# A change to a kernel

A Trainium2 kernel in raw Bass. Each change is traced through the code before it is run; then its result is given, and at the end why.

## The inputs

From the reference program:

~~~python
kernel_name = 'mk_audio_tower_d4_tok_audfeat512_r4_7ce488'
~~~

The reference program's inputs, by name, type and shape:

~~~text
x: float32 [4, 750, 128]
L0_tok_weight: float32 [128, 384]
L0_tok_bias: float32 [128]
L0_attn_expand: float32 [128, 544]
L0_attn_project: float32 [256, 128]
L0_attn_position_bias_mult: float32 []
L0_ffn_gfc1_w: float32 [128, 128]
L0_ffn_gfc1_b: float32 [128]
L0_ffn_gfc2_w: float32 [8, 128]
L0_ffn_gfc2_b: float32 [8]
L0_ffn_W1: float32 [512, 128]
L0_ffn_b1: float32 [512]
L0_ffn_W2: float32 [128, 512]
L0_ffn_b2: float32 [128]
L0_ffn_ln_g: float32 [128]
L0_ffn_ln_b: float32 [128]
L0_ffn_tv_W1: float32 [8, 512, 128]
L0_ffn_tv_b1: float32 [8, 512]
L0_ffn_tv_W2: float32 [8, 128, 512]
L0_ffn_tv_b2: float32 [8, 128]
L0_ffn_tv_ln_g: float32 [8, 128]
L0_ffn_tv_ln_b: float32 [8, 128]
L1_attn_Wq: float32 [128, 128]
L1_attn_bq: float32 [128]
L1_attn_Wk: float32 [128, 128]
L1_attn_bk: float32 [128]
L1_attn_Wv: float32 [128, 128]
L1_attn_bv: float32 [128]
L1_attn_Wo: float32 [128, 128]
L1_attn_bo: float32 [128]
L1_ffn_gate_Wk: float32 [128, 128]
L1_ffn_gate_bk: float32 [128]
L1_ffn_expert_queries: float32 [8, 128]
L1_ffn_Wqkv: float32 [8, 384, 128]
L1_ffn_bqkv: float32 [8, 384]
L1_ffn_Wo: float32 [8, 128, 128]
L1_ffn_bo: float32 [8, 128]
L1_ffn_g1: float32 [8, 128]
L1_ffn_be1: float32 [8, 128]
L1_ffn_W1: float32 [8, 512, 128]
L1_ffn_bf1: float32 [8, 512]
L1_ffn_W2: float32 [8, 128, 512]
L1_ffn_bf2: float32 [8, 128]
L1_ffn_g2: float32 [8, 128]
L1_ffn_be2: float32 [8, 128]
L2_attn_Wq: float32 [128, 128]
L2_attn_Wk: float32 [128, 128]
L2_attn_Wv: float32 [128, 128]
L2_attn_W1: float32 [16, 256]
L2_attn_b1: float32 [16]
L2_attn_W2: float32 [1, 16]
L2_attn_b2: float32 [1]
L2_ffn_attn_w: float32 [128, 1]
L2_ffn_attn_b: float32 [1]
L2_ffn_gate_w: float32 [128, 8]
L2_ffn_gate_b: float32 [8]
L2_ffn_w1: float32 [8, 128, 512]
L2_ffn_b1: float32 [8, 512]
L2_ffn_w2: float32 [8, 512, 128]
L2_ffn_b2: float32 [8, 128]
L3_attn_Wq: float32 [1024, 128]
L3_attn_Wk: float32 [1024, 128]
L3_attn_Wv: float32 [1024, 128]
L3_attn_Wo: float32 [128, 1024]
L3_ffn_gate_w: float32 [128, 8]
L3_ffn_gate_b: float32 [8]
L3_ffn_w1: float32 [8, 128, 256]
L3_ffn_b1: float32 [8, 256]
L3_ffn_w2: float32 [8, 256, 128]
L3_ffn_b2: float32 [8, 128]
~~~

## The kernel

This version passes the check below. Parts that the changes do not touch are left out, as marked.

~~~python
from contextlib import ExitStack, contextmanager
# ... lines 2 to 8 stand in the diff
XY = mybir.AxisListType.XY
B, T_IN, D = 4, 750, 128
CONTEXT = 3
T = T_IN - CONTEXT + 1
P = 128
NT = (T + P - 1) // P
TP = NT * P
H0 = 3 * P
HALVES = ((0, H0), (H0, T))
E = 8
QK0 = 16
HD = D // E
F = 512
FT = F // P
F3 = 256
WINDOW = 128
PAD = WINDOW // 2
TPAD = TP + 2 * PAD
# ... lines 27 to 35 stand in the diff
W4_UP, W4_DOWN, W4_BIAS, W4_END = 0, 256, 512, 514
CONST = [
    ("ident", P), ("ones", P), ("onehot8", 8), ("rank8", 8),
# ... lines 39 to 42 left out
    ("rope_cos", T), ("rope_sin", T), ("v1", P), ("o1", P), ("band", 2 * P),
    ("gate_k", P), ("gate_kb", 1), ("queries", 8),
    ("q2", P), ("k2", P), ("v2", P), ("hq2", P), ("hk2", P), ("b1_2", 1), ("w2_2", 1),
# ... lines 46 to 53 stand in the diff
    for name, width in parts:
        out[name] = (at, width)
        at += width
    return out, at
CONST_AT, CONST_END = offsets(CONST)
ROWS_AT, ROWS_END = offsets(ROWS)
SEMAPHORES = [
    "loop_entered", "consts_loaded", "decay_ready", "setup_done", "x_loaded", "x_free", "h_free", "h_stored", "wts_free", "wts_loaded0", "wts_loaded1",
    "operand_ready",
    "feat_ready", "feat_done",
    "tok_ready", "tok_done_v", "tok_done_a",
    "turned0", "turned1", "copied0", "copied1",
# ... lines 66 to 71 stand in the diff
class Tally:
    def __init__(self, engine, per_turn):
        self.engine, self.per_turn, self.n, self.loops = engine, per_turn, {}, []
    def now(self, name):
        value = self.n.get(name, 0)
        for register, loop in self.loops:
            per = self.per_turn.get((self.engine, loop, name), 0)
            if per:
                value = register * per + value
        return value
    def take(self, name, count=1):
        self.n[name] = self.n.get(name, 0) + count
        return self.now(name)
    @contextmanager
    def loop(self, eng, name, turns, entered):
        before = dict(self.n)
        eng.sem_inc(entered, 1)
        with eng.Fori(0, turns) as i:
            self.loops.append((i, name))
            yield i
            self.loops.pop()
        for key, n in list(self.n.items()):
            per = n - before.get(key, 0)
            self.per_turn[(self.engine, name, key)] = per
            self.n[key] = before.get(key, 0) + turns * per
def key_tiles(n):
    return list(range((n + P - 1) // P))
class Attention:
    def __init__(self, units, keys, scale, mask=None, additive=False):
        self.units, self.keys, self.scale, self.mask, self.additive = units, keys, scale, mask, additive
def causal_keys(tile):
# ... lines 103 to 111 stand in the diff
    with ExitStack() as ctx:
        def sb(name, shape, dt=F32):
            return ctx.enter_context(nc.sbuf_tensor(name, shape, dt))
        S = {name: ctx.enter_context(nc.semaphore(name)) for name in SEMAPHORES}
        ps = ctx.enter_context(nc.psum_tensor("ps", [P, 8, 512], F32))
# ... lines 117 to 119 left out
        wts = sb("wts", [P, 2, W1_END])
        wrow = sb("wrow", [P, 2, 7 * P])
        xT = sb("xT", [P, TP + CONTEXT - 1])
        h = sb("h", [P, NT, D])
        xn = sb("xn", [P, NT, D])
        x1 = sb("x1", [P, NT, D])
        y = sb("y", [P, NT, D])
        att = sb("att", [P, NT, D])
        xnT = sb("xnT", [P, TPAD])
# ... lines 129 to 135 stand in the diff
        probs = sb("probs", [P, 2, TP])
        probsT = sb("probsT", [P, 6, P])
# ... lines 138 to 148 left out
        rtotal = sb("rtotal", [P, 2])
        half_sum = sb("half_sum", [P, 2])
# ... lines 151 to 156 stand in the diff
        lnb = sb("lnb", [P, P])
        pool_w = sb("pool_w", [P, P])
# ... lines 159 to 161 left out
        pick = sb("pick", [P, NT, 8])
        cand = sb("cand", [P, NT, 8])
# ... lines 164 to 169 stand in the diff
        def R(name):
            at, width = ROWS_AT[name]
            return rows[:, at:at + width]
        ident, ones = C("ident"), C("ones")
        xT_ = xnT[:, PAD:PAD + TP]
        onerow = const[0:1, CONST_AT["ones"][0]:CONST_AT["ones"][0] + P]
        def row(ap):
            return ap[0:1]
        def tile_of(ap, t):
            return ap[:, t * P:(t + 1) * P]
        def flat(ap):
            return ap[:, :, :].rearrange("p t d -> p (t d)")
        def wrow_of(k, r):
# ... lines 183 to 188 stand in the diff
            n = spec.keys(u)
            if spec.mask == "band":
                return C("band")
            at = CONST_AT[spec.mask][0] + (NT - 1 - u % NT) * P
# ... lines 193 to 195 left out
        def _(sp):
            n = Tally("sync", per_turn)
# ... lines 198 to 203 stand in the diff
                sp.dma_start(wts[:, k, 0:src.shape[2]], src[at, :, :]).then_inc(S[f"wts_loaded{k}"], 16)
# ... lines 205 to 214 stand in the diff
                            load(src, srow, pair * 2 + k, k)
                sp.wait_ge(S["wts_free"], n.now("wts_free") + 2)
# ... lines 217 to 219 left out
                sp.dma_start(A["out"][b, full:T, :], h[0:T - full, NT - 1, :]).then_inc(S["h_stored"], 16)
                sp.wait_ge(S["h_stored"], n.take("h_stored", 32))
                sp.sem_inc(S["h_free"], 1)
        @block.gpsimd
        def _(pool):
# ... lines 225 to 227 left out
            def power(times):
                for _ in range(times):
                    pool.wait_ge(S["var_ready"], n.take("var_ready"))
# ... lines 231 to 239 stand in the diff
            def turn(src):
                pe.wait_ge(S["operand_ready"], n.take("operand_ready"))
                for half in range(2):
                    for t in range(3):
                        mm = pe.transpose(ps[:, 4 + half, t * P:(t + 1) * P], src[:, 3 * half + t, :], ident)
                    mm.then_inc(S[f"turned{half}"], 1)
                for half in range(2):
                    pe.wait_ge(S[f"copied{half}"], n.take(f"copied{half}"))
            def feat(blocks, rhs):
                base = n.now("feat_done")
                i = 0
                for w in blocks:
                    m = w.shape[1]
                    for lo, hi in HALVES:
                        if i >= 4:
                            pe.wait_ge(S["feat_done"], base + (i - 3))
                        pe.matmul(ps[0:m, i % 4, 0:hi - lo], w, rhs[:, lo:hi], start=True, stop=True)\
                            .then_inc(S["feat_ready"], 1)
                        i += 1
                pe.wait_ge(S["feat_done"], n.take("feat_done", i))
            def tok(tiles, products, done, width=D):
                base = n.now(done)
                for t in range(tiles):
                    if t >= 4:
                        pe.wait_ge(S[done], base + (t - 3))
                    terms = products(t)
                    for i, (lhs, rhs) in enumerate(terms):
                        mm = pe.matmul(ps[:, 4 + t % 4, 0:width], lhs, rhs, start=(i == 0), stop=(i == len(terms) - 1))
                    mm.then_inc(S["tok_ready"], 1)
                pe.wait_ge(S[done], n.take(done, tiles))
            def attention(spec, query, key, value, dv):
                def scores(u):
                    keys = spec.keys(u)
                    width = keys if keys <= 512 else keys // 2
                    parts = range(keys // width)
                    for a in parts:
                        mm = pe.matmul(ps[:, 2 * (u % 2) + a, 0:width], query(u), key(u)[:, a * width:(a + 1) * width],
# ... lines 277 to 286 left out
                    else:
                        mm.then_inc(S["scores_ready"], 1)
                def spread_out(u):
                    pe.wait_ge(S["probs_ready"], n.take("probs_ready"))
                    tiles = key_tiles(spec.keys(u))
                    for half in range(2):
                        for j in tiles[3 * half:3 * half + 3]:
                            mm = pe.transpose(ps[:, 4 + half, (j % 3) * P:(j % 3 + 1) * P],
                                              probs[:, u % 2, j * P:(j + 1) * P], ident)
                        if tiles[3 * half:]:
                            mm.then_inc(S[f"turned{half}"], 1)
                def weigh(u):
                    tiles = key_tiles(spec.keys(u))
                    for j in tiles:
                        if j % 3 == 0:
                            pe.wait_ge(S[f"copied{j // 3}"], n.take(f"copied{j // 3}"))
                        mm = pe.matmul(ps[:, 6 + u % 2, 0:dv], probsT[:, j, :], value(u, j),
                                       start=(j == 0), stop=(j == len(tiles) - 1))
                    mm.then_inc(S["heads_ready"], 1)
                scores(0)
                scores(1)
                for u in range(spec.units):
                    spread_out(u)
# ... lines 310 to 315 stand in the diff
                tw = C("tok_w")
                tok(NT, lambda t: [(onerow, row(R("tok_b")))] +
                    [(xT[:, t * P + i:(t + 1) * P + i], tw[:, i * P:(i + 1) * P]) for i in range(CONTEXT)], "tok_done_v")
# ... lines 319 to 331 left out
                pe.matmul(ps[:, 4, 0:8], spread[:, :], C("gfc2"), start=True, stop=True).then_inc(S["tok_ready"], 1)
# ... lines 333 to 339 left out
                tok(NT + 1, lambda t: [(vrow[:, t * P:(t + 1) * P], row(R("bv1"))), (tile_of(xnT, t), C("v1"))],
                    "tok_done_v")
                pe.wait_ge(S["operand_ready"], n.take("operand_ready"))
                attention(LAYER1, lambda u: tile_of(QT[:, 0, :], u), lambda u: keyT[:, u * P:(u + 2) * P],
                          lambda u, j: V[:, u + j, :], D)
                turn(att)
                tok(NT, lambda t: [(onerow, row(R("bo1"))), (tile_of(attT, t), C("o1"))], "tok_done_v")
# ... lines 347 to 372 stand in the diff
                feat([C("hq2")], QT[:, 0, :])
                feat([C("hk2")], KT[:, 0, :])
# ... lines 375 to 380 left out
                pe.matmul(ps[:, 4, 0:8], spread[:, :], C("gate_w2"), start=True, stop=True).then_inc(S["tok_ready"], 1)
                pe.wait_ge(S["tok_done_v"], n.take("tok_done_v"))
                with n.loop(pe, "l2", E // 2, S["loop_entered"]):
                    for k in range(2):
                        w = wts[:, k, :]
                        pe.wait_ge(S[f"wts_loaded{k}"], n.take(f"wts_loaded{k}", 32))
# ... lines 387 to 391 left out
                with n.loop(pe, "l3", E // 2, S["loop_entered"]):
                    for k in range(2):
                        w = wts[:, k, :]
                        pe.wait_ge(S[f"wts_loaded{k}"], n.take(f"wts_loaded{k}", 16))
                        feat([w[:, W3_Q:W3_Q + P], w[:, W3_K:W3_K + P]], xT_)
                        tok(NT, lambda t: [(tile_of(xT_, t), w[:, W3_V:W3_V + P])], "tok_done_v")
# ... lines 398 to 400 left out
                        tok(NT, lambda t: [(tile_of(attT, t), w[:, W3_O:W3_O + P])], "tok_done_v")
                turn(xn)
                tok(NT, lambda t: [(onerow, row(R("gate_b3"))), (tile_of(xT_, t), C("gate_w3"))], "tok_done_v", 8)
                with n.loop(pe, "l4", E // 2, S["loop_entered"]):
                    for k in range(2):
                        w = wts[:, k, :]
                        pe.wait_ge(S[f"wts_loaded{k}"], n.take(f"wts_loaded{k}", 32))
# ... lines 408 to 412 left out
        def _(act):
            n = Tally("scalar", per_turn)
            def turned(dst):
                act.wait_ge(S["turned1"], n.take("turned1"))
                act.activation(dst[:, H0:T], ps[:, 5, 0:T - H0], ACT.Copy).then_inc(S["copied1"], 1)
            def feat(blocks):
                i = 0
                for func, dst, opts in blocks:
                    for half, (lo, hi) in enumerate(HALVES):
                        act.wait_ge(S["feat_ready"], n.take("feat_ready"))
                        more = {"accum_out": half_sum[:, half:half + 1]} if "sums" in opts else {}
                        act.activation(dst[:, lo:hi], ps[0:dst.shape[0], i % 4, 0:hi - lo], func,
                                       bias=opts.get("bias", 0.0), **more).then_inc(S["feat_done"], 1)
                        i += 1
            def gelu_rows(dst):
                for t in range(NT):
                    act.wait_ge(S["tok_ready"], n.take("tok_ready"))
                    act.activation(dst[:, t, :], ps[:, 4 + t % 4, 0:D], ACT.Gelu).then_inc(S["tok_done_a"], 1)
            def attention(spec):
# ... lines 432 to 438 left out
                def exponentials(u):
                    act.wait_ge(S["max_ready"], n.take("max_ready"))
                    keys = spec.keys(u)
                    src = masked[:, u % 2, 0:keys] if spec.mask else scores_ap(u, keys)
                    dst = probs[:, u % 2, 0:keys] if spec.mask else cut(probs[:, u % 2, 0:keys], keys)
                    act.activation(dst, src, ACT.Exp, bias=neg_top[:, u % 2:u % 2 + 1],
                                   scale=1.0 if spec.mask else spec.scale,
# ... lines 446 to 464 left out
                            tanh_layer(u + 2)
                        exponentials(u + 2)
# ... lines 467 to 473 stand in the diff
                turned(xT_)
                feat([(ACT.Copy, QT[0:QK0, 0, :], {}), (ACT.Copy, KT[0:QK0, 0, :], {}),
                      (ACT.Copy, hid[:, 0, :], {}), (ACT.Gelu, hid[:, 1, :], {})])
                for t in range(NT):
                    act.wait_ge(S["tok_ready"], n.take("tok_ready"))
                    act.activation(y[:, t, :], ps[:, 4 + t % 4, P:2 * P], ACT.Gelu)
                    act.activation(V[:, t, :], ps[:, 4 + t % 4, 0:P], ACT.Copy).then_inc(S["tok_done_a"], 1)
# ... lines 481 to 493 left out
                turned(attT)
                n.take("tok_ready", NT)
                turned(xT_)
# ... lines 497 to 514 stand in the diff
                feat([(ACT.Identity, hid[:, 3, :], {"bias": C("b1_2")})])
                feat([(ACT.Copy, hid[:, 2, :], {})])
                attention(LAYER2)
# ... lines 518 to 546 left out
        def _(v):
            n = Tally("vector", per_turn)
            def over(ap, tiles, width):
                return ap.unsqueeze(1).to_broadcast([P, tiles, width])
            def ready():
                v.drain().then_inc(S["operand_ready"], 1)
            def norm(src, dst):
                for t in range(NT):
                    v.bn_stats(stats[:, t, :], src[:, t, :])
                v.drain()
                for t in range(NT):
                    v.bn_aggr(mv[:, t, :], stats[:, t, :])
                v.drain()
                v.tensor_scalar(var[:, :], mv[:, :, 1], EPS, None, ALU.add).then_inc(S["var_ready"], 1)
                v.wait_ge(S["rstd_ready"], n.take("rstd_ready"))
                for t in range(NT):
                    v.tensor_scalar(dst[:, t, :], src[:, t, :], mv[:, t, 0:1], rstd[:, t:t + 1],
                                    ALU.subtract, ALU.mult)
                v.drain()
            def turned(dst):
                v.wait_ge(S["turned0"], n.take("turned0"))
                v.tensor_copy(dst[:, 0:H0], ps[:, 4, 0:H0]).then_inc(S["copied0"], 1)
            def tok(tiles, use, done=True):
                for t in range(tiles):
                    v.wait_ge(S["tok_ready"], n.take("tok_ready"))
                    use(t, ps[:, 4 + t % 4, :]).then_inc(S["tok_done_v"], 1)
            def keep_values(t, product):
# ... lines 574 to 576 left out
            def attention(spec, dst):
                def peak(u):
# ... lines 579 to 589 left out
                        v.tensor_scalar(top[:, i:i + 1], top[:, i:i + 1], R("b2_2"), None, ALU.add)
                        v.drain()
                        v.tensor_tensor(neg_top[:, i:i + 1], R("b2_2"), top[:, i:i + 1], ALU.subtract)\
                            .then_inc(S["max_ready"], 1)
                    else:
                        v.tensor_scalar(neg_top[:, i:i + 1], top[:, i:i + 1], -1.0 if spec.mask else -spec.scale,
                                        None, ALU.mult).then_inc(S["max_ready"], 1)
                def copy_half(u):
                    tiles = min(3, len(key_tiles(spec.keys(u))))
                    v.wait_ge(S["turned0"], n.take("turned0"))
                    v.tensor_copy(flat(probsT[:, 0:tiles, :]), ps[:, 4, 0:tiles * P]).then_inc(S["copied0"], 1)
                def divide(u):
                    v.reciprocal(rtotal[:, u % 2:u % 2 + 1], total[:, u % 4:u % 4 + 1])
                    v.drain()
                    v.wait_ge(S["heads_ready"], n.take("heads_ready"))
# ... lines 605 to 614 left out
            def gating(tiles, over_all):
# ... lines 616 to 635 left out
                step(v.tensor_tensor(L2, L, wide(M), ALU.subtract).then_inc(S["logits_ready"], 1))
# ... lines 637 to 646 left out
                step(v.tensor_tensor(PK, PK, CD, ALU.add))
                step(v.tensor_tensor(EX, EX, PK, ALU.mult))
                over_sum(gates[:, :, 0:tiles].rearrange("p e t -> p t e"), EX, EX, 1e-9 if over_all else 0.0)
# ... lines 650 to 664 stand in the diff
                    v.drain()
                    if e:
# ... lines 667 to 672 stand in the diff
            v.sem_inc(S["x_free"], 1)
            v.sem_inc(S["wts_free"], 2)
            with n.loop(v, "batch", B, S["loop_entered"]):
# ... lines 676 to 682 left out
                v.wait_ge(S["feat_done"], n.take("feat_done", 8))
                v.tensor_tensor(hid[:, 2, 0:T], hid[:, 0, 0:T], hid[:, 1, 0:T], ALU.mult)
                n.take("tok_ready", NT)
                v.wait_ge(S["tok_done_a"], n.take("tok_done_a", NT))
# ... lines 687 to 698 left out
                v.wait_ge(S["feat_done"], n.take("feat_done", 2))
# ... lines 700 to 703 left out
                v.wait_ge(S["tok_ready"], n.take("tok_ready"))
                v.tensor_tensor(g8[:, :], ps[:, 4, 0:8], R("gfc2_b"), ALU.add)
# ... lines 706 to 725 left out
                v.tensor_tensor(flat(h), flat(h), flat(y), ALU.add)
                v.drain()
                norm(h, xn)
# ... lines 729 to 734 stand in the diff
                    v.drain()
                    v.tensor_tensor(dst, masked[:, 0, 0:T], masked[:, 1, 0:T], ALU.add)
# ... lines 737 to 746 left out
                turned(xT_)
                n.take("feat_done", 2)
                tok(NT, lambda t, product: v.tensor_scalar(lg[:, t, :], product[:, 0:8], float(D) ** -0.5, None,
# ... lines 750 to 786 stand in the diff
                n.take("feat_done", 4)
                tok(NT, keep_values)
                v.wait_ge(S["feat_done"], n.take("feat_done", 4))
# ... lines 790 to 794 left out
                v.tensor_reduce(hqb[:, :], pairs, X, ALU.add).then_inc(S["query_part_ready"], 1)
# ... lines 796 to 802 left out
                v.wait_ge(S["feat_done"], n.take("feat_done", 2))
                v.tensor_reduce(pooled[:, 0:1], hid[:, 0, 0:T], X, ALU.max)
                v.drain()
                v.tensor_scalar(pooled[:, 0:1], pooled[:, 0:1], R("pool_b"), None, ALU.add)
                v.drain()
                v.tensor_tensor(pooled[:, 1:2], R("pool_b"), pooled[:, 0:1], ALU.subtract)\
# ... lines 809 to 819 left out
                tok(1, lambda t, product: v.tensor_tensor(lg[:, 0, :], product[:, 0:8], R("gate_b2"), ALU.add))
                v.drain()
                gating(1, True)
                with n.loop(v, "l2", E // 2, S["loop_entered"]) as pair:
                    for k in range(2):
# ... lines 825 to 827 left out
                        v.wait_ge(S["tok_done_a"], n.take("tok_done_a", NT))
                        v.scalar_tensor_tensor(flat(h), flat((y, x1)[k]), gcol[:, 0:1], flat(h), ALU.mult, ALU.add)
                        v.drain().then_inc(S["wts_free"], 1)
# ... lines 831 to 833 left out
                with n.loop(v, "l3", E // 2, S["loop_entered"]):
                    for k in range(2):
# ... lines 836 to 841 left out
                        v.drain().then_inc(S["wts_free"], 1)
# ... lines 843 to 848 left out
                with n.loop(v, "l4", E // 2, S["loop_entered"]) as pair:
                    for k in range(2):
# ... lines 851 to 854 left out
                        v.drain().then_inc(S["wts_free"], 1)
def _layout(a):
# ... lines 857 to 860 left out
    def columns(b, tiles):
        return b.reshape(tiles, P).T
# ... lines 863 to 874 left out
    const = {
# ... lines 876 to 898 left out
        "hq2": np.tile(a["L2_attn_W1"][:, :D].T, (1, 8)), "hk2": np.tile(a["L2_attn_W1"][:, D:].T, (1, 8)),
        "b1_2": np.tile(a["L2_attn_b1"], 8)[:, None], "w2_2": np.tile(a["L2_attn_W2"][0], 8)[:, None],
        "pool_w": a["L2_ffn_attn_w"], "gate_w2": a["L2_ffn_gate_w"], "gate_w3": a["L3_ffn_gate_w"],
    }
# ... lines 903 to 924 stand in the diff
        "const": np.concatenate([const[name].reshape(P, width) for name, width in CONST], 1),
# ... lines 926 to 931 stand in the diff
                                        columns(a["L2_ffn_b1"][e], FT)], 1) for e in range(E)]),
        "l2_rows": a["L2_ffn_b2"],
        "l3": np.stack([np.concatenate([a[f"L3_attn_W{c}"][e * D:(e + 1) * D].T for c in "qkv"] +
# ... lines 935 to 954 left out
~~~

## The check

Each version is built for the chip and then run in the instruction-level simulator with its race detector on. The run must end, and the outputs must be finite and agree with the reference within bounds. A version can fail by a data race, a semaphore race, a deadlock, NaN or inf, wrong values, a read of memory that it has not written, or a refusal by the build. The simulator fills memory that was never written with NaN and refuses most reads of bytes that still belong to an earlier tile.

## Change 1, to the kernel above

~~~diff
--- before.py
+++ after.py
@@ -2,7 +2,7 @@
 import concourse.bass as bass
 from concourse import mybir
 F32 = mybir.dt.float32
-I32 = mybir.dt.int32
+BF16 = mybir.dt.bfloat16
 ALU = mybir.AluOpType
 ACT = mybir.ActivationFunctionType
 X = mybir.AxisListType.X
@@ -27,9 +27,9 @@
 EPS = 1e-5
 MERGE = 0.03
 FAR = -1.0e30
-W1_Q, W1_K, W1_V, W1_O, W1_UP, W1_DOWN = 0, 256, 512, 640, 768, 1280
-W1_BIAS = 1792
-W1_END = W1_BIAS + 8
+W1_Q, W1_K, W1_V, W1_O, W1_UP, W1_DOWN = 0, 128, 256, 384, 512, 1024
+W1_BIAS = 1536
+W1_END = W1_BIAS + 6
 R_BV, R_BO, R_BF2, R_G1, R_BE1, R_G2, R_BE2 = range(7)
 W2_UP, W2_DOWN, W2_BIAS, W2_END = 0, 512, 1024, 1028
 W3_Q, W3_K, W3_V, W3_O, W3_END = 0, 128, 256, 384, 512
@@ -46,8 +46,8 @@
     ("pool_w", 1), ("gate_w2", 8), ("gate_w3", 8),
 ]
 ROWS = [
-    ("tok_b", P), ("mult", 1), ("gfc2_b", 8), ("b2", P), ("tv_b2", E * P), ("ln_g", P), ("tv_ln_g", E * P),
-    ("ln_b", P), ("tv_ln_b", E * P), ("bv1", P), ("bo1", P), ("b2_2", 1), ("pool_b", 1), ("gate_b2", 8), ("gate_b3", 8),
+    ("tok_b", P), ("mult", 1), ("gfc2_b", 8), ("b2", P), ("tv_b2", E * P), ("ln_g", P),
+    ("ln_b", P), ("bv1", P), ("bo1", P), ("b2_2", 1), ("pool_b", 1), ("gate_b2", 8), ("gate_b3", 8),
 ]
 def offsets(parts):
     at, out = 0, {}
@@ -66,6 +66,11 @@
     "var_ready", "rstd_ready",
     "scores_ready", "max_ready", "probs_ready", "heads_ready",
     "hidden_ready", "hidden_used",
+    "expert_q_ready", "parts_ready", "stacks_loaded",
+    "peak_ready", "peak_done",
+    "shift_split",
+    "ring_ready", "ring_done",
+    "head_done",
     "query_part_ready",
     "logits_ready", "exps_ready",
 ]
@@ -103,9 +108,28 @@
     return min((tile + 1) * P, T)
 LAYER0 = Attention(NT, lambda u: causal_keys(u % NT), 0.25, "rel")
 LAYER1 = Attention(NT, lambda u: 2 * P, float(D) ** -0.5, "band")
-EXPERT = Attention(E * NT, lambda u: T, float(HD) ** -0.5)
 LAYER2 = Attention(NT, lambda u: T, 1.0, additive=True)
 LAYER3 = Attention(NT, lambda u: causal_keys(u % NT), float(D) ** -0.5, "causal")
+Q_PARTS, K_PARTS = (0, 0, 1, 0, 1, 2), (0, 1, 0, 2, 1, 0)
+STACK = len(Q_PARTS) * HD
+SHIFT = 2
+AHEAD = 9
+PT_RING = 4
+def expert_steps():
+    units, lag = E * NT, 2
+    for m in range(AHEAD):
+        yield "peak", m
+        if m == NT:
+            yield "shift", 0
+    for n in range(units + lag):
+        if n < units:
+            yield "scores", n
+        if n + AHEAD < units:
+            yield "peak", n + AHEAD
+        if n % NT == 4 and n // NT + 1 < E:
+            yield "shift", n // NT + 1
+        if n >= lag:
+            yield "weigh", n - lag
 def cut(ap, n):
     return ap if n <= 512 else ap.rearrange("p (a n) -> p a n", a=2)
 def audio_tower(nc, A, per_turn):
@@ -129,7 +153,6 @@
         attT = sb("attT", [P, TP])
         QT = sb("QT", [P, 2, TP])
         KT = sb("KT", [P, 2, TP])
-        keyT = sb("keyT", [P, TPAD])
         V = sb("V", [P, NT + 1, D])
         hid = sb("hid", [P, FT, TP])
         masked = sb("masked", [P, 2, TP])
@@ -151,6 +174,14 @@
         pooled = sb("pooled", [P, 4])
         spread = sb("spread", [P, P])
         g8 = sb("g8", [P, 8])
+        parts = sb("parts", [P, 2, 3, TP], BF16)
+        q_stack = sb("q_stack", [P, E, TP], BF16)
+        k_stack = sb("k_stack", [STACK + SHIFT, E, TP], BF16)
+        identb = sb("identb", [P, P], BF16)
+        V17 = sb("V17", [P, NT, E, HD + 1])
+        peaks = sb("peaks", [P, 2, NT])
+        peaks2 = sb("peaks2", [P, 2, NT, SHIFT], BF16)
+        rsum = sb("rsum", [P, NT])
         add_w = sb("add_w", [P, 2 * P])
         hqb = sb("hqb", [P, TP // 8])
         lng = sb("lng", [P, P])
@@ -164,6 +195,7 @@
         m1 = sb("m1", [P, NT])
         gates = sb("gates", [P, 8, NT])
         gcol = sb("gcol", [P, NT])
+        keyT = q_stack[:, :, :].rearrange("p e t -> p (e t)").bitcast(F32)[:, 0:TPAD]
         def C(name):
             at, width = CONST_AT[name]
             return const[:, at:at + width]
@@ -183,6 +215,10 @@
             return wrow[:, k, r * P:(r + 1) * P]
         def scores_ap(u, n):
             return ps[:, 2 * (u % 2), 0:n] if n <= 512 else ps[:, 2 * (u % 2):2 * (u % 2) + 2, 0:n // 2]
+        def probsT_ring(n):
+            return (probs, masked)[n % PT_RING // 2][:, n % 2, :]
+        def keys_in(j):
+            return min(P, T - j * P)
         def tanh_ring(g):
             return hid[:, g % 4, :] if g % 4 < 2 else masked[:, g % 4 - 2, :]
         def mask_ap(spec, u):
@@ -198,6 +234,8 @@
             sp.dma_start(const[:, :], A["const"]).then_inc(S["consts_loaded"], 16)
             sp.dma_start(rows[:, :], A["rows"].broadcast_to([P, ROWS_END])).then_inc(S["consts_loaded"], 16)
             sp.dma_start(tv[:, :, :], A["tv"]).then_inc(S["consts_loaded"], 16)
+            sp.dma_start(flat(hid)[:, 0:2 * E * P], A["merge_rows"].broadcast_to([P, 2 * E * P]))\
+                .then_inc(S["consts_loaded"], 16)
             sp.sem_inc(S["h_free"], 1)
             def load(src, srow, at, k):
                 sp.wait_ge(S["wts_free"], n.take("wts_free"))
@@ -205,10 +243,25 @@
                 if srow is not None:
                     sp.dma_start(wrow[:, k, 0:srow.shape[1]], srow[at, :].partition_broadcast(P))\
                         .then_inc(S[f"wts_loaded{k}"], 16)
+            def stacks():
+                sp.wait_ge(S["parts_ready"], n.take("parts_ready"))
+                for i, (stack, order) in enumerate(((q_stack, Q_PARTS), (k_stack, K_PARTS))):
+                    for g, part in enumerate(order):
+                        sp.dma_start(stack[g * HD:(g + 1) * HD, :, 0:T],
+                                     parts[:, i, part, 0:T])\
+                            .then_inc(S["stacks_loaded"], 16)
             with n.loop(sp, "batch", B, S["loop_entered"]) as b:
                 sp.wait_ge(S["x_free"], n.take("x_free"))
                 sp.dma_start(xT[:, 0:T_IN], A["xT"][b, :, :]).then_inc(S["x_loaded"], 16)
-                for stage, src, srow in (("l1", A["l1"], A["l1_rows"]), ("l2", A["l2"], A["l2_rows"]),
+                load(A["l1"], A["l1_rows"], 0, 0)
+                load(A["l1"], A["l1_rows"], 1, 1)
+                stacks()
+                with n.loop(sp, "l1", E // 2 - 1, S["loop_entered"]) as pair:
+                    for k in range(2):
+                        stacks()
+                        load(A["l1"], A["l1_rows"], pair * 2 + (k + 2), k)
+                stacks()
+                for stage, src, srow in (("l2", A["l2"], A["l2_rows"]),
                                          ("l3", A["l3"], None), ("l4", A["l4"], A["l4_rows"])):
                     with n.loop(sp, stage, E // 2, S["loop_entered"]) as pair:
                         for k in range(2):
@@ -231,9 +284,9 @@
                     pool.tensor_tensor(rstd[:, :], var[:, :], minus_half[:, :], ALU.pow).then_inc(S["rstd_ready"], 1)
             with n.loop(pool, "batch", B, S["loop_entered"]):
                 power(6)
-                with n.loop(pool, "l1", E // 2, S["loop_entered"]):
+                with n.loop(pool, "l1", E // 2 - 1, S["loop_entered"]):
                     power(4)
-                power(4)
+                power(4 + 4)
         @block.tensor
         def _(pe):
             n = Tally("tensor", per_turn)
@@ -310,6 +363,58 @@
                     if u + 2 < spec.units:
                         scores(u + 2)
                     weigh(u)
+            def expert_attention():
+                ring0, peak0, head0 = n.now("ring_done"), n.now("peak_done"), n.now("head_done")
+                entry = {}
+                pe.wait_ge(S["stacks_loaded"], n.take("stacks_loaded", 2 * len(Q_PARTS) * 16))
+                def bank():
+                    i = len(entry)
+                    if i >= 3:
+                        pe.wait_ge(S["ring_done"], ring0 + (i - 2))
+                    return ps[:, i % 3, :]
+                for what, n_ in expert_steps():
+                    head, j = n_ // NT, n_ % NT
+                    if what == "peak":
+                        if n_ >= 2:
+                            pe.wait_ge(S["peak_done"], peak0 + (n_ - 1))
+                        m = keys_in(j)
+                        for a in range(2):
+                            mm = pe.matmul(ps[0:m, 3 + 2 * (n_ % 2) + a, 0:T // 2],
+                                           q_stack[0:STACK, head, j * P:j * P + m],
+                                           k_stack[0:STACK, head, a * T // 2:(a + 1) * T // 2], start=True, stop=True)
+                        mm.then_inc(S["peak_ready"], 1)
+                    elif what == "shift":
+                        pe.wait_ge(S["shift_split"], n.take("shift_split"))
+                        for half in range(2):
+                            out = bank()
+                            for t in range(3):
+                                mm = pe.matmul(out[STACK:STACK + SHIFT, t * P:(t + 1) * P],
+                                               peaks2[:, n_ % 2, 3 * half + t, :], identb[:, :], start=True, stop=True)
+                            mm.then_inc(S["ring_ready"], 1)
+                            entry[("shift", n_, half)] = len(entry)
+                    elif what == "scores":
+                        if j == 0:
+                            pe.wait_ge(S["ring_done"], ring0 + (entry[("shift", head, 1)] + 1))
+                        m = keys_in(j)
+                        for half, (lo, hi) in enumerate(HALVES):
+                            out = bank()
+                            pe.matmul(out[0:m, 0:hi - lo], k_stack[:, head, j * P:j * P + m], q_stack[0:STACK + SHIFT, head, lo:hi],
+                                      start=True, stop=True).then_inc(S["ring_ready"], 1)
+                            entry[("scores", n_, half)] = len(entry)
+                    else:
+                        pe.wait_ge(S["ring_done"], ring0 + (entry[("scores", n_, 1)] + 1))
+                        if j == 0 and head >= 1:
+                            pe.wait_ge(S["head_done"], head0 + head)
+                        m = keys_in(j)
+                        for t in range(NT):
+                            mm = pe.matmul(ps[:, 7, t * 32:t * 32 + HD + 1], probsT_ring(n_)[0:m, t * P:(t + 1) * P],
+                                           V17[0:m, j, head, :], start=(j == 0 and t == 0), stop=(j == NT - 1),
+                                           skip_group_check=True)
+                        if j == NT - 1:
+                            mm.then_inc(S["heads_ready"], 1)
+                n.take("ring_done", len(entry))
+                n.take("peak_done", E * NT)
+                n.take("head_done", E)
             pe.wait_ge(S["setup_done"], 1)
             with n.loop(pe, "batch", B, S["loop_entered"]):
                 pe.wait_ge(S["x_loaded"], n.take("x_loaded", 16))
@@ -347,26 +452,33 @@
                 turn(xn)
                 feat([C("gate_k")], xT_)
                 tok(NT, lambda t: [(tile_of(hid[:, 0, :], t), C("queries"))], "tok_done_v", 8)
-                with n.loop(pe, "l1", E // 2, S["loop_entered"]):
-                    for k in range(2):
-                        w = wts[:, k, :]
-                        pe.wait_ge(S[f"wts_loaded{k}"], n.take(f"wts_loaded{k}", 32))
-                        feat([w[:, W1_Q + i * P:W1_Q + (i + 1) * P] for i in range(4)], xT_)
-                        tok(NT, lambda t: [(onerow, row(wrow_of(k, R_BV))), (tile_of(xT_, t), w[:, W1_V:W1_V + P])],
-                            "tok_done_v")
-                        def head(ap, u):
-                            q = 32 * ((u // NT) % 4)
-                            return ap[q:q + HD, (u // NT) // 4, :]
-                        attention(EXPERT, lambda u: tile_of(head(QT, u), u % NT), lambda u: head(KT, u),
-                                  lambda u, j: V[:, j, (u // NT) * HD:(u // NT + 1) * HD], HD)
-                        turn(att)
-                        tok(NT, lambda t: [(onerow, row(wrow_of(k, R_BO))), (tile_of(attT, t), w[:, W1_O:W1_O + P])],
-                            "tok_done_v")
-                        turn(x1)
-                        feat([w[:, W1_UP + f * P:W1_UP + (f + 1) * P] for f in range(FT)], attT)
-                        tok(NT, lambda t: [(onerow, row(wrow_of(k, R_BF2)))] +
-                            [(tile_of(hid[:, f, :], t), w[:, W1_DOWN + f * P:W1_DOWN + (f + 1) * P]) for f in range(FT)],
-                            "tok_done_a")
+                def project(k):
+                    w = wts[:, k, :]
+                    pe.wait_ge(S[f"wts_loaded{k}"], n.take(f"wts_loaded{k}", 32))
+                    feat([w[:, W1_Q:W1_Q + P], w[:, W1_K:W1_K + P]], xT_)
+                    tok(NT, lambda t: [(onerow, row(wrow_of(k, R_BV))), (tile_of(xT_, t), w[:, W1_V:W1_V + P])],
+                        "tok_done_v")
+                def finish(k):
+                    w = wts[:, k, :]
+                    turn(att)
+                    tok(NT, lambda t: [(onerow, row(wrow_of(k, R_BO))), (tile_of(attT, t), w[:, W1_O:W1_O + P])],
+                        "tok_done_v")
+                    turn(x1)
+                    feat([w[:, W1_UP + f * P:W1_UP + (f + 1) * P] for f in range(FT)], attT)
+                    tok(NT, lambda t: [(onerow, row(wrow_of(k, R_BF2)))] +
+                        [(tile_of(hid[:, f, :], t), w[:, W1_DOWN + f * P:W1_DOWN + (f + 1) * P]) for f in range(FT)],
+                        "tok_done_a")
+                project(0)
+                with n.loop(pe, "l1", E // 2 - 1, S["loop_entered"]):
+                    for k in range(2):
+                        expert_attention()
+                        project(1 - k)
+                        finish(k)
+                expert_attention()
+                project(1)
+                finish(0)
+                expert_attention()
+                finish(1)
                 turn(xn)
                 feat([C("q2"), C("k2")], xT_)
                 tok(NT, lambda t: [(tile_of(xT_, t), C("v2"))], "tok_done_v")
@@ -467,7 +579,7 @@
             def gate_exponentials(tiles):
                 act.wait_ge(S["logits_ready"], n.take("logits_ready"))
                 act.activation(ex[:, 0:tiles, :], lg2[:, 0:tiles, :], ACT.Exp).then_inc(S["exps_ready"], 1)
-            act.wait_ge(S["consts_loaded"], 48)
+            act.wait_ge(S["consts_loaded"], 64)
             act.activation(C("rel"), C("rel"), ACT.Sigmoid, bias=R("mult")).then_inc(S["decay_ready"], 1)
             with n.loop(act, "batch", B, S["loop_entered"]):
                 n.take("tok_ready", NT)
@@ -497,18 +609,44 @@
                 feat([(ACT.Identity, hid[:, 0, :], {"bias": C("gate_kb")})])
                 n.take("tok_ready", NT)
                 gate_exponentials(NT)
-                with n.loop(act, "l1", E // 2, S["loop_entered"]):
-                    for k in range(2):
-                        bias = wts[:, k, W1_BIAS:W1_BIAS + 8]
-                        feat([(ACT.Identity, (QT, KT)[i // 2][:, i % 2, :], {"bias": bias[:, i:i + 1]})
-                              for i in range(4)])
-                        n.take("tok_ready", NT)
-                        attention(EXPERT)
-                        turned(attT)
-                        n.take("tok_ready", NT)
-                        turned(attT)
-                        feat([(ACT.Gelu, hid[:, f, :], {"bias": bias[:, 4 + f:5 + f]}) for f in range(FT)])
-                        gelu_rows(y)
+                def project(k):
+                    bias = wts[:, k, W1_BIAS:W1_BIAS + 6]
+                    feat([(ACT.Identity, (QT, KT)[i][:, 0, :], {"bias": bias[:, i:i + 1]}) for i in range(2)])
+                    n.take("tok_ready", NT)
+                def finish(k):
+                    bias = wts[:, k, W1_BIAS:W1_BIAS + 6]
+                    turned(attT)
+                    n.take("tok_ready", NT)
+                    turned(attT)
+                    feat([(ACT.Gelu, hid[:, f, :], {"bias": bias[:, 2 + f:3 + f]}) for f in range(FT)])
+                    gelu_rows(y)
+                def expert_attention():
+                    i = 0
+                    for what, n_ in expert_steps():
+                        if what not in ("scores", "shift"):
+                            continue
+                        for lo, hi in HALVES:
+                            act.wait_ge(S["ring_ready"], n.take("ring_ready"))
+                            if what == "shift":
+                                act.activation(q_stack[STACK:STACK + SHIFT, n_, lo:hi],
+                                               ps[STACK:STACK + SHIFT, i % 3, 0:hi - lo], ACT.Copy)\
+                                    .then_inc(S["ring_done"], 1)
+                            else:
+                                m = keys_in(n_ % NT)
+                                act.activation(probsT_ring(n_)[0:m, lo:hi], ps[0:m, i % 3, 0:hi - lo], ACT.Exp,
+                                               scale=float(HD) ** -0.5).then_inc(S["ring_done"], 1)
+                            i += 1
+                project(0)
+                with n.loop(act, "l1", E // 2 - 1, S["loop_entered"]):
+                    for k in range(2):
+                        expert_attention()
+                        project(1 - k)
+                        finish(k)
+                expert_attention()
+                project(1)
+                finish(0)
+                expert_attention()
+                finish(1)
                 turned(xT_)
                 feat([(ACT.Copy, QT[:, 0, :], {}), (ACT.Copy, KT[:, 0, :], {})])
                 n.take("tok_ready", NT)
@@ -650,15 +788,20 @@
             def gate_column(e, tiles):
                 v.tensor_copy(gcol[:, 0:tiles], gates[:, e, 0:tiles])
                 v.drain()
-            for buf in (xT, xnT, attT, keyT, add_w):
+            for buf in (xT, xnT, attT, add_w):
                 v.memset(buf[:, :], 0.0)
-            for buf in (QT, KT, hid, probs, masked):
+            v.memset(peaks[:, :, :], 0.0)
+            v.memset(V17[:, :, :, HD:HD + 1], 1.0)
+            v.memset(k_stack[STACK:STACK + SHIFT, :, :], -1.0)
+            for buf in (QT, KT, probs, masked):
                 v.memset(buf[:, :, :], 0.0)
             v.drain()
-            v.wait_ge(S["consts_loaded"], 48)
+            v.wait_ge(S["consts_loaded"], 64)
+            v.tensor_copy(identb[:, :], ident)
             v.tensor_scalar(add_w[:, P:P + 8], C("onehot8"), C("w2_2"), None, ALU.mult)
             v.tensor_scalar(pool_w[:, :], ones, C("pool_w"), None, ALU.mult)
-            for out, base, tasks in ((lng, R("ln_g"), R("tv_ln_g")), (lnb, R("ln_b"), R("tv_ln_b"))):
+            for out, base, at in ((lng, R("ln_g"), 0), (lnb, R("ln_b"), E * P)):
+                tasks = flat(hid)[:, at:at + E * P]
                 for e in range(E):
                     dst = out[:, :] if e == 0 else spread[:, :]
                     v.tensor_tensor(dst, tasks[:, e * P:(e + 1) * P], base, ALU.subtract)
@@ -667,6 +810,8 @@
                         v.tensor_tensor(out[:, :], out[:, :], spread[:, :], ALU.add)
                         v.drain()
                 v.scalar_tensor_tensor(out[:, :], out[:, :], MERGE, base, ALU.mult, ALU.add)
+            v.drain()
+            v.memset(hid[:, :, :], 0.0)
             v.wait_ge(S["decay_ready"], 1)
             v.tensor_tensor(C("rel"), C("rel"), C("causal"), ALU.add)
             v.drain().then_inc(S["setup_done"], 1)
@@ -729,6 +874,8 @@
                 ready()
                 turned(xT_)
                 v.wait_ge(S["feat_done"], n.take("feat_done", 8))
+                v.memset(keyT[:, 0:PAD], 0.0)
+                v.memset(keyT[:, PAD + T:TPAD], 0.0)
                 for i, dst in ((0, QT[:, 0, 0:T]), (2, keyT[:, PAD:PAD + T])):
                     v.tensor_tensor(masked[:, 0, 0:T], hid[:, i, 0:T], C("rope_cos"), ALU.mult)
                     v.tensor_tensor(masked[:, 1, 0:T], hid[:, i + 1, 0:T], C("rope_sin"), ALU.mult)
@@ -750,37 +897,86 @@
                                                            ALU.mult))
                 v.drain()
                 gating(NT, True)
-                with n.loop(v, "l1", E // 2, S["loop_entered"]) as pair:
-                    for k in range(2):
-                        def rows_over(r):
-                            return over(wrow_of(k, r), NT, D)
-                        n.take("feat_done", 8)
-                        tok(NT, keep_values)
-                        attention(EXPERT, lambda u: att[:, u % NT, (u // NT) * HD:(u // NT + 1) * HD])
-                        ready()
-                        turned(attT)
-                        tok(NT, lambda t, product: v.tensor_tensor(y[:, t, :], product[:, 0:D], xn[:, t, :], ALU.add))
-                        v.drain()
-                        norm(y, x1)
-                        v.tensor_tensor(x1[:, :, :], x1[:, :, :], rows_over(R_G1), ALU.mult)
-                        v.drain()
-                        v.tensor_tensor(x1[:, :, :], x1[:, :, :], rows_over(R_BE1), ALU.add)
-                        ready()
-                        turned(attT)
-                        n.take("feat_done", 8)
-                        n.take("tok_ready", NT)
-                        v.wait_ge(S["tok_done_a"], n.take("tok_done_a", NT))
-                        v.tensor_tensor(flat(y), flat(y), flat(x1), ALU.add)
-                        v.drain()
-                        norm(y, y)
-                        v.tensor_tensor(y[:, :, :], y[:, :, :], rows_over(R_G2), ALU.mult)
-                        gate_column(pair * 2 + k, NT)
-                        v.tensor_tensor(y[:, :, :], y[:, :, :], rows_over(R_BE2), ALU.add)
-                        v.drain()
-                        for t in range(NT):
-                            v.scalar_tensor_tensor(h[:, t, :], y[:, t, :], gcol[:, t:t + 1], h[:, t, :],
-                                                   ALU.mult, ALU.add)
-                        v.drain().then_inc(S["wts_free"], 1)
+                def project():
+                    v.wait_ge(S["feat_done"], n.take("feat_done", 4))
+                    for i, src in ((0, QT), (1, KT)):
+                        v.tensor_copy(parts[:, i, 0, 0:T], src[:, 0, 0:T])
+                    v.drain()
+                    for i, src in ((0, QT), (1, KT)):
+                        v.tensor_tensor(src[:, 1, 0:T], src[:, 0, 0:T], parts[:, i, 0, 0:T], ALU.subtract)
+                    v.drain()
+                    for i, src in ((0, QT), (1, KT)):
+                        v.tensor_copy(parts[:, i, 1, 0:T], src[:, 1, 0:T])
+                    v.drain()
+                    for i, src in ((0, QT), (1, KT)):
+                        v.tensor_tensor(parts[:, i, 2, 0:T], src[:, 1, 0:T], parts[:, i, 1, 0:T], ALU.subtract)
+                    v.drain().then_inc(S["parts_ready"], 1)
+                    tok(NT, lambda t, product: v.tensor_copy(V17[:, t, :, 0:HD], product[:, 0:D].rearrange(
+                        "p (h d) -> p h d", h=E)))
+                def expert_attention():
+                    for what, n_ in expert_steps():
+                        head, j = n_ // NT, n_ % NT
+                        if what == "peak":
+                            m = keys_in(j)
+                            v.wait_ge(S["peak_ready"], n.take("peak_ready"))
+                            v.tensor_reduce(peaks[0:m, head % 2, j:j + 1],
+                                            ps[0:m, 3 + 2 * (n_ % 2):5 + 2 * (n_ % 2), 0:T // 2], XY, ALU.max)\
+                                .then_inc(S["peak_done"], 1)
+                            if j == NT - 1:
+                                v.drain()
+                                v.tensor_copy(peaks2[:, head % 2, :, 0], peaks[:, head % 2, :])
+                                v.drain()
+                                v.tensor_tensor(peaks2[:, head % 2, :, 1], peaks[:, head % 2, :],
+                                                peaks2[:, head % 2, :, 0], ALU.subtract).then_inc(S["shift_split"], 1)
+                        elif what == "weigh" and j == NT - 1:
+                            v.wait_ge(S["heads_ready"], n.take("heads_ready"))
+                            sums = ps[:, 7, 0:32 * NT].rearrange("p (t c) -> p t c", c=32)
+                            v.tensor_scalar(rsum[:, :], sums[:, :, HD], 1e-30, None, ALU.max)
+                            v.drain()
+                            v.reciprocal(rsum[:, :], rsum[:, :])
+                            v.drain()
+                            v.tensor_tensor(att[:, :, head * HD:(head + 1) * HD], sums[:, :, 0:HD],
+                                            rsum[:, :].unsqueeze(2).to_broadcast([P, NT, HD]), ALU.mult)\
+                                .then_inc(S["head_done"], 1)
+                    v.drain()
+                def finish(e, k):
+                    def rows_over(r):
+                        return over(wrow_of(k, r), NT, D)
+                    ready()
+                    turned(attT)
+                    tok(NT, lambda t, product: v.tensor_tensor(y[:, t, :], product[:, 0:D], xn[:, t, :], ALU.add))
+                    v.drain()
+                    norm(y, x1)
+                    v.tensor_tensor(x1[:, :, :], x1[:, :, :], rows_over(R_G1), ALU.mult)
+                    v.drain()
+                    v.tensor_tensor(x1[:, :, :], x1[:, :, :], rows_over(R_BE1), ALU.add)
+                    ready()
+                    turned(attT)
+                    n.take("feat_done", 8)
+                    n.take("tok_ready", NT)
+                    v.wait_ge(S["tok_done_a"], n.take("tok_done_a", NT))
+                    v.tensor_tensor(flat(y), flat(y), flat(x1), ALU.add)
+                    v.drain()
+                    norm(y, y)
+                    v.tensor_tensor(y[:, :, :], y[:, :, :], rows_over(R_G2), ALU.mult)
+                    gate_column(e, NT)
+                    v.tensor_tensor(y[:, :, :], y[:, :, :], rows_over(R_BE2), ALU.add)
+                    v.drain()
+                    for t in range(NT):
+                        v.scalar_tensor_tensor(h[:, t, :], y[:, t, :], gcol[:, t:t + 1], h[:, t, :],
+                                               ALU.mult, ALU.add)
+                    v.drain().then_inc(S["wts_free"], 1)
+                project()
+                with n.loop(v, "l1", E // 2 - 1, S["loop_entered"]) as pair:
+                    for k in range(2):
+                        expert_attention()
+                        project()
+                        finish(pair * 2 + k, k)
+                expert_attention()
+                project()
+                finish(E - 2, 0)
+                expert_attention()
+                finish(E - 1, 1)
                 norm(h, xn)
                 ready()
                 turned(xT_)
@@ -903,22 +1099,19 @@
     rows = {
         "tok_b": a["L0_tok_bias"], "mult": a["L0_attn_position_bias_mult"].reshape(1), "gfc2_b": a["L0_ffn_gfc2_b"],
         "b2": a["L0_ffn_b2"], "tv_b2": a["L0_ffn_tv_b2"].reshape(-1), "ln_g": a["L0_ffn_ln_g"],
-        "tv_ln_g": a["L0_ffn_tv_ln_g"].reshape(-1), "ln_b": a["L0_ffn_ln_b"],
-        "tv_ln_b": a["L0_ffn_tv_ln_b"].reshape(-1), "bv1": a["L1_attn_bv"], "bo1": a["L1_attn_bo"],
+        "ln_b": a["L0_ffn_ln_b"], "bv1": a["L1_attn_bv"], "bo1": a["L1_attn_bo"],
         "b2_2": a["L2_attn_b2"], "pool_b": a["L2_ffn_attn_b"], "gate_b2": a["L2_ffn_gate_b"],
         "gate_b3": a["L3_ffn_gate_b"],
     }
-    def heads_apart(w):
-        out = np.zeros((E, 32) + w.shape[1:], f32)
-        out[:, :HD] = w.reshape((E, HD) + w.shape[1:])
-        return out.reshape((2, P) + w.shape[1:])
+    def places_first(w):
+        return w.reshape((E, HD) + w.shape[1:]).swapaxes(0, 1).reshape(w.shape)
     l1, l1r = [], []
     for e in range(E):
         wq, wk, wv = a["L1_ffn_Wqkv"][e].reshape(3, D, D)
         bq, bk, bv = a["L1_ffn_bqkv"][e].reshape(3, D)
-        l1.append(np.concatenate([heads_apart(wq).reshape(2 * P, D).T, heads_apart(wk).reshape(2 * P, D).T, wv.T,
+        l1.append(np.concatenate([places_first(wq).T, places_first(wk).T, wv.T,
                                   a["L1_ffn_Wo"][e].T, a["L1_ffn_W1"][e].T, down(a["L1_ffn_W2"][e], FT),
-                                  heads_apart(bq).T, heads_apart(bk).T, columns(a["L1_ffn_bf1"][e], FT)], 1))
+                                  places_first(bq)[:, None], places_first(bk)[:, None], columns(a["L1_ffn_bf1"][e], FT)], 1))
         l1r.append(np.concatenate([bv, a["L1_ffn_bo"][e], a["L1_ffn_bf2"][e], a["L1_ffn_g1"][e], a["L1_ffn_be1"][e],
                                    a["L1_ffn_g2"][e], a["L1_ffn_be2"][e]]))
     out = {
@@ -926,6 +1119,7 @@
         "rows": np.concatenate([rows[name].reshape(width) for name, width in ROWS])[None],
         "tv": np.stack([np.concatenate([a["L0_ffn_tv_W1"][e].T, down(a["L0_ffn_tv_W2"][e], FT)], 1)
                         for e in range(E)], 1),
+        "merge_rows": np.concatenate([a["L0_ffn_tv_ln_g"].reshape(-1), a["L0_ffn_tv_ln_b"].reshape(-1)])[None],
         "xT": a["x"].transpose(0, 2, 1),
         "l1": np.stack(l1), "l1_rows": np.stack(l1r),
         "l2": np.stack([np.concatenate([a["L2_ffn_w1"][e], down(a["L2_ffn_w2"][e].T, FT),
~~~

### Trace

1. Hunks in order.
- `BF16` replaces `I32`.
- W1 columns shrink and `W1_END` becomes 1542.
- `tv_ln_*` leave ROWS, and `merge_rows` is loaded into `hid`.
- New semaphores: `expert_q_ready`, `parts_ready`, `stacks_loaded`, `peak_*`, `shift_split`, `ring_*`, `head_done`.
- `expert_steps` schedules peak, shift, scores and weigh.
- New buffers: `parts`, `q_stack`, `k_stack`, `identb`, `V17`, `peaks`, `peaks2`, `rsum`. `keyT` becomes a view of `q_stack`.
- The sync queue gains `stacks()`, and l1 becomes 3 turns plus peeled ends.
- `power(4 + 4)` replaces one trailing call.
- Tensor, scalar and vector streams get `project`, `expert_attention` and `finish`, with `project` of the next expert placed between attention and `finish`. PSUM: ring banks 0-2, peaks 3-6, weigh bank 7.
- The host packs weights with `places_first`.

2. Layout. `places_first` puts feature (head e, place d) on row d*8+e. The DMA fills `stack[g*HD:(g+1)*HD, :, 0:T]`, shape [16, 8, 748], from `parts[:, i, part, 0:T]`, shape [128, 748]. Row-major order makes row d*8+e land at partition d, head e. The counts match at 128*748. Whether the builder accepts unequal ranks is not settled by the printed lines.

3. Shift rows. `peaks2[:, n_ % 2, 3 * half + t, :]` is [128, 2] and the output starts at partition 96, a legal column tile. `k_stack` rows 96:98 are -1 and `q_stack` rows 96:98 hold the high and low parts of the peak, so scores arrive as q·k minus peak, at most near 0. Exp does not overflow. Tile 5 has m = 748-640 = 108; rows 108+ of `peaks` are 0 from `v.memset(peaks[:, :, :], 0.0)`, so the transposing product sees no NaN.

4. Does any weigh read unwritten bytes? `probsT_ring(n_)[0:m, t * P:(t + 1) * P]` reaches column 767 while exp writes to 747. `probs` and `masked` are cleared in setup. Columns 748-767 give rows past T, and `sums` is floored at 1e-30, so the reciprocal stays finite. `V17` column 16 is memset to 1.0; the rest comes from `project` before use.

5. Bank 7 accumulation. `start=(j == 0 and t == 0)` clears the bank's bits; t = 1..5 find clear bits on disjoint 32-column slots and overwrite; j = 1..5 add. The Trainium skill's PSUM page states this idiom, with disjoint columns. The arithmetic holds.

6. Ring order. Step n issues scores n, and weigh n-3 was issued at step n-1. Slot n%4 was last read by weigh n-4, earlier on the tensor queue, whose matmuls complete in program order. Exp n waits on `ring_ready`, so the slot is free. PSUM entry i waits `ring_done` for entry i-3, the same bank. Shift h precedes scores 6h: shift 0 comes after peak 6, and shift 1 comes at n = 4 after peak 13, where head 1 needs peaks 6..11. No cycle: the vector stream follows the same schedule, and weigh 5's division at step 7 releases weigh 6 at step 8.

7. Peaks. Peak n waits `peak_done` for peak n-2, whose banks it reuses. Peak 47 uses banks 5 and 6; shift 7 waits for `shift_split`, which the vector engine increments after reduction 47. Banks 3-6 are therefore free when the attention ends.

8. The sync queue: 1 + 6 + 1 = 8 `stacks()` calls against eight `project` calls, and 8 l1 loads against 8 `wts_free` increments. `stacks()` for expert e+1 overwrites `q_stack` only after `parts_ready`, which follows `feat_done`, which follows the tensor queue's projection, itself after the last attention matmul. Ordered. Each full `stacks_loaded` batch is 12*16 = 192, awaited whole.

9. `hid` as a staging buffer: 2048 of 3072 columns are filled; the vector waits for 64, computes, drains, then memsets `hid` before `setup_done`. Ordered. `keyT` takes 3584 of `q_stack`'s 12288 bytes; its pad is cleared each batch and its readers finish before l1.

10. Space: parts 9216, stacks 24576, V17 3264 and smaller ones, against about 13.8 KB removed. Net growth is near 23.5 KB; the total cannot be formed from the printed lines.

11. The handover from attention to the next projection. The last weigh (n = 47, head 7) ends with `mm.then_inc(S["heads_ready"], 1)`. The vector then runs `tensor_scalar`, `reciprocal` and `tensor_tensor`, the first and last reading `ps[:, 7, 0:32 * NT]`, and increments `head_done`. Does the tensor queue wait for that eighth increment? Within the call the only wait is `if j == 0 and head >= 1`, up to `head0 + 7`, which covers heads 0..6. At the end stands `n.take("head_done", E)` with no wait around it.

12. What follows is `project(1 - k)`. Its waits: `wts_loaded{k}`, then `feat` into banks 0-3, closed by `feat_done` >= base + 4, then `tok(NT, ...)`. In `tok`, t = 0..3 issue with no wait (`if t >= 4`), into `4 + t % 4`, so t = 3 writes bank 7, columns 0-127. That overlaps columns 0-127 of head 7's sums.

13. Can any of these waits carry the vector's progress? `feat_done` comes from the scalar engine, whose `project` waits only on `feat_ready`, and whose `expert_attention` waits only on `ring_ready`. Neither follows the vector's last division. `wts_loaded1` for expert 1 comes from `load(A["l1"], A["l1_rows"], 1, 1)` before any attention. For expert 2, the load waits `wts_free` from `finish(0)`, which precedes attention 1 on the vector queue. Step 7's `shift_split` predates weigh 47. So no chain leads from the head 7 reads to the bank 7 write.

14. Occurrence: expert 0's attention followed by `project(1)`, and again for experts 1 to 6. Expert 7 is followed by `finish(1)`, where `turn(att)` waits `operand_ready`, which closes that one. In time, the four projection matmuls and their activations probably outlast three short vector instructions, so values may come out right; yet the order rests on speed alone. The PSUM page requires semaphore guarding by bank and quadrant.

15. The other handover: the next attention's first weigh into bank 7 has no `head_done` wait, but `tok` in `project` ends with `tok_done_v` for all six tiles, and the vector reaches those after head 7. That closes.

16. Weighing: layout, bits, ring and peak handshakes close. Unproved are total space and acceptance of the DMA ranks. The concrete fault is bank 7, written by `project`'s tile 3 while head 7's vector reads are unordered with it. A detector that follows semaphore order should report it in the first batch; one that only notices overlap in time could let it through. The forecast is a data race.

Verdict before the run: it fails with a data race (chance of passing: 29 in 100).

### Result

The version failed with a data race.

~~~text
PsumBankConflict: PSUM bank conflict (core 0): PE WRITE(ps) and the earlier DVE READ(ps) both use PSUM bank 7, partitions 0-31, and nothing orders them: the earlier instruction is DVE instruction #444 and engine PE is only synchronized with DVE instructions through #441.
Prior Instruction I-12558 : DVE TensorTensor out=[dt.float32@att_set+112:[[768, 128], [128, 6], [1, 16]]] in=[dt.float32@ps_set+3584:[[4096, 128], [32, 6], [1, 16]], dt.float32@rsum_set:[[6, 128], [1, 6], [0, 16]]] op=AluOpType.mult  update:S[head_done]++1
Current Instruction I-2169 :  PE Matmult out=[dt.float32@ps_set+3584:[[4096, 128], [1, 128]]] in=[dt.float32@wrow_set+896:[[1792, 1], [1, 128]], dt.float32@const_set+128:[[8405, 1], [1, 128]]] start_tensor_calc=True stop_tensor_calc=False tile_size=(32, 128) tile_position=(0, 0) 
~~~

## Trying a fix

Steps 11 to 13 found it: PE's bank 7 write is `tok`'s t = 3 bias matmul in `project`, DVE #444 is the head's closing `tensor_tensor`, and PE is synchronized only through #441. PE must wait for the eighth `head_done`; the bare `n.take` already counts it.

~~~diff
--- before.py
+++ after.py
@@ -415,5 +415,5 @@
                 n.take("ring_done", len(entry))
                 n.take("peak_done", E * NT)
-                n.take("head_done", E)
+                pe.wait_ge(S["head_done"], n.take("head_done", E))
             pe.wait_ge(S["setup_done"], 1)
             with n.loop(pe, "batch", B, S["loop_entered"]):
~~~

The wait reaches `head0 + 8`, and the vector's eighth increment depends only on `heads_ready`, which PE has already issued, so no cycle arises and no count changes. The other two bare takes are covered: the last weigh waits for the last `ring_done`, and shift 7 follows reduction 47. The remaining risk is a fault later in the batch, or wrong values in the bf16 split, that the early stop hid. Chance of passing: 83 in 100.

The patched version passed the check.

The pass bears out the missing `head_done` wait; the patched version was not run on a chip. The patch cures the fault. It gives up the overlap of head 7's division with the next `feat`; a wait just before `tok` in `project`, which was not run, would keep it. The forecast's "depends only on `heads_ready`" is too narrow: the vector queue also waits for `peak_ready` beforehand, raised earlier by PE, so the absence of a cycle stands.

## Why change 1 failed

The PSUM page of the Trainium skill asks for a semaphore guard by bank and quadrant, and a count taken without `wait_ge` guards nothing. Before the change `turn(att)` came right after the attention, and its `operand_ready` wait followed the vector's last division. The change put `project` in between. On a chip an overlap raises `PSUM_COLLISION` and corrupts reads; whether the projection's `feat` always outlasts the vector work is not run.

The trace in hindsight. Steps 11 to 13 decided it, and they hold. Step 4 leans on left-out lines for what later stages leave in `probs` and `masked` columns 748-767, and the duration remark in step 14 is a guess. The patched version settles the two doubts left open in steps 2 and 10: the space fits and the DMA ranks are accepted. It also bears out the closed suspicions on `hid`, `keyT`, the ring and the stacks for the check.

To carry over. Where a hand-written tally keeps the semaphore counts, check that every count taken at a phase's end is wrapped in `wait_ge`, or that another wait orders the next phase's first conflicting accesses to the memory that the count guards (in PSUM, any access to the same bank and quadrant) after the other engine's last access to it.
